# A change to a kernel

A Trainium2 kernel in Tile for eight cores. Each change is traced through the code before it is run; then its result is given, and at the end why.

## The inputs

From the reference program:

~~~python
kernel_name = 'mk_xattn_ffn_d2_seqx_r4_316195'
~~~

The reference program's inputs, by name, type and shape, before any split over the cores:

~~~text
x: bfloat16 [16, 112, 256]
ctx_1024: bfloat16 [16, 375, 256]
L0_xattn_Wq: bfloat16 [256, 256]
L0_xattn_bq: bfloat16 [256]
L0_xattn_Wk: bfloat16 [256, 256]
L0_xattn_bk: bfloat16 [256]
L0_xattn_Wv: bfloat16 [256, 256]
L0_xattn_bv: bfloat16 [256]
L0_xattn_Wo: bfloat16 [256, 256]
L0_xattn_bo: bfloat16 [256]
L0_ffn_classifier_weight: bfloat16 [40, 256]
L0_ffn_e_score_correction_bias: bfloat16 [40]
L0_ffn_gate_up_proj: bfloat16 [40, 256, 256]
L0_ffn_down_proj: bfloat16 [32, 256, 128]
L1_xattn_Wq: bfloat16 [256, 256]
L1_xattn_bq: bfloat16 [256]
L1_xattn_Wk: bfloat16 [256, 256]
L1_xattn_bk: bfloat16 [256]
L1_xattn_Wv: bfloat16 [256, 256]
L1_xattn_bv: bfloat16 [256]
L1_xattn_Wp: bfloat16 [256, 256]
L1_xattn_bp: bfloat16 [256]
L1_ffn_w_gate: bfloat16 [704, 256]
L1_ffn_w_up: bfloat16 [704, 256]
L1_ffn_w_down: bfloat16 [256, 704]
~~~

## The kernel

This version passes the check below.

~~~python
from concourse import bass, mybir
AF = mybir.ActivationFunctionType
OP = mybir.AluOpType
AX = mybir.AxisListType
BF = mybir.dt.bfloat16
F16 = mybir.dt.float16
F32 = mybir.dt.float32
F32R = mybir.dt.float32r
I32 = mybir.dt.int32
NT = 112
H = 256
NC = 384
NE = 32
FF = 704
MAGIC = 4194304.0
TIE = 1.0 + 2.0 ** -21
SHIFT = (2.0, 16.0)
def input_shard_spec():
    s = ("core_a", "core_b", "hbm")
    return {"x": (s, None, None), "ctx_1024": (s, None, None)}
def kernel(tc, ins, outs):
    nc = tc.nc
    V, S, G, T = nc.vector, nc.scalar, nc.gpsimd, nc.tensor
    out = outs[0]
    with (
        tc.sbuf_pool(name="cst", bufs=1) as cst,
        tc.sbuf_pool(name="wk", bufs=2) as wk,
        tc.sbuf_pool(name="wk3", bufs=2) as wk3,
        tc.tile_pool(name="ps_s", bufs=2, space=bass.MemoryType.PSUM) as ps_s,
        tc.tile_pool(name="ps_o", bufs=1, space=bass.MemoryType.PSUM) as ps_o,
        tc.tile_pool(name="ps_g", bufs=3, space=bass.MemoryType.PSUM) as ps_g,
        tc.tile_pool(name="ps_w", bufs=1, space=bass.MemoryType.PSUM) as ps_w,
        tc.tile_pool(name="ps_a", bufs=1, space=bass.MemoryType.PSUM) as ps_a,
    ):
        def ps(pool, dt=F32):
            n = 512 if dt in (F32, F32R) else 1024
            return pool.tile([128, n], dt, tag="t", name="ps")
        onesf = cst.tile([128, 128], F32, name="onesf")
        G.memset(onesf[:], 1.0)
        identf = cst.tile([128, 128], F32, name="identf")
        G.affine_select(out=identf[:], in_=onesf[:], compare_op=OP.is_equal, fill=0.0, base=0,
                        pattern=[[-1, 128]], channel_multiplier=1)
        ident = cst.tile([128, 128], F16, name="ident")
        V.tensor_copy(out=ident[:], in_=identf[:])
        identb = cst.tile([128, 128], BF, name="identb")
        V.tensor_copy(out=identb[:], in_=identf[:])
        mhalf = cst.tile([128, 1], F32, name="mhalf")
        V.memset(mhalf[:], -0.5)
        ma = cst.tile([128, 1], F32, name="ma")
        mb = cst.tile([128, 1], F32, name="mb")
        cmask = cst.tile([128, 1], F32, name="cmask")
        G.affine_select(out=ma[:], in_=onesf[:, 0:1], compare_op=OP.is_ge, fill=0.0, base=111,
                        pattern=[[0, 1]], channel_multiplier=-1)
        G.affine_select(out=mb[:], in_=onesf[:, 0:1], compare_op=OP.is_ge, fill=0.0, base=-121,
                        pattern=[[0, 1]], channel_multiplier=1)
        V.tensor_tensor(out=cmask[:], in0=ma[:], in1=mb[:], op=OP.add)
        pidx = cst.tile([128, 1], I32, name="pidx")
        G.iota(pidx[:], pattern=[[0, 1]], base=0, channel_multiplier=1)
        pand = cst.tile([128, 1], I32, name="pand")
        V.tensor_single_scalar(out=pand[:], in_=pidx[:], scalar=16, op=OP.bitwise_and)
        pf = cst.tile([128, 1], F32, name="pf")
        V.tensor_copy(out=pf[:], in_=pand[:])
        qmask = cst.tile([128, 2, 2], F32, name="qmask")
        for L, sc in ((0, 0.25), (1, -0.25)):
            V.tensor_scalar(out=qmask[:, L, 1:2], in0=pf[:], scalar1=sc / 16.0, scalar2=None, op0=OP.mult)
            V.tensor_scalar(out=qmask[:, L, 0:1], in0=pf[:], scalar1=-sc / 16.0, scalar2=sc, op0=OP.mult, op1=OP.add)
        selc = cst.tile([128, 32], F32, name="selc")
        G.tensor_tensor(out=selc[:], in0=identf[:, 0:32], in1=identf[:, 32:64], op=OP.add)
        sel = cst.tile([128, 32], F16, name="sel")
        G.tensor_copy(out=sel[:], in_=selc[:])
        x_in = []
        for b in range(2):
            t = cst.tile([NT, H], BF, name=f"xin{b}")
            nc.scalar.dma_start(out=t[:], in_=ins["x"][b])
            x_in.append(t)
        ctxT = cst.tile([128, 2, 2, NC], BF, name="ctxT")
        def ld_ctx(b):
            c = ins["ctx_1024"][b]
            nc.sync.dma_start_transpose(out=ctxT[:, :, b, 0:368], in_=c[0:368, :])
            nc.sync.dma_start_transpose(out=ctxT[:, :, b, 368:384], in_=c[359:375, :])
        wqT, wkT, woT = {}, {}, {}
        wvT = cst.tile([128, 2, 512], BF, name="wvT")
        def ld_w(dst, name):
            nc.sync.dma_start_transpose(out=dst, in_=ins[name][:, :])
        for L in range(2):
            wqT[L] = cst.tile([128, 2, H], BF, name=f"wqT{L}")
            wkT[L] = cst.tile([128, 2, H], BF, name=f"wkT{L}")
            woT[L] = cst.tile([128, 2, H], BF, name=f"woT{L}")
        p0, p1 = "L0_xattn_", "L1_xattn_"
        wnat = {}
        for n in (p0 + "Wk", p0 + "Wq", p0 + "Wv", p1 + "Wv", p0 + "Wo"):
            t = cst.tile([128, 2, H], BF, name="n_" + n)
            nc.scalar.dma_start(out=t[:], in_=ins[n].rearrange("(a p) h -> p a h", p=128))
            wnat[n] = t
        ld_ctx(0)
        ld_ctx(1)
        wcn = cst.tile([40, H], BF, name="wcn")
        nc.scalar.dma_start(out=wcn[:], in_=ins["L0_ffn_classifier_weight"][:, :])
        wcT = cst.tile([128, 2, 40], BF, name="wcT")
        bcol = cst.tile([128, 4, 2], BF, name="bcol")
        bqc = cst.tile([128, 4, 2], F32, name="bqc")
        bob = cst.tile([NT, 2, H], BF, name="bob")
        bof = [cst.tile([NT, H], F32, name=f"bof{L}") for L in range(2)]
        ebias = cst.tile([NT, 40], BF, name="ebias")
        def ld_bias():
            for i, n in enumerate((p0 + "bq", p0 + "bv", p1 + "bq", p1 + "bv")):
                G.dma_start(out=bcol[:, i, :], in_=ins[n].rearrange("(m p) -> p m", p=128))
            for i, n in enumerate((p0 + "bo", p1 + "bp")):
                G.dma_start(out=bob[:, i, :],
                                    in_=ins[n].rearrange("(o h) -> o h", o=1).broadcast_to([NT, H]))
            G.dma_start(
                out=ebias[:],
                in_=ins["L0_ffn_e_score_correction_bias"].rearrange("(o h) -> o h", o=1).broadcast_to([NT, 40]),
            )
            V.tensor_copy(out=bqc[:], in_=bcol[:])
        def out_bias(L, pool):
            p = ps(pool)
            for m in range(2):
                T.matmul(p[:NT, :H], bcol[:, 2 * L + 1, m:m + 1].broadcast_to([128, NT]), woT[L][:, m, :],
                         start=m == 0, stop=m == 1)
            V.tensor_tensor(out=bof[L][:], in0=p[:NT, :H], in1=bob[:, L, :], op=OP.add)
        fw = cst.tile([128, 4608], BF, name="fw")
        fw_g = fw[:, 0:1536].rearrange("p (a h) -> p a h", a=6)
        fw_u = fw[:, 1536:3072].rearrange("p (a h) -> p a h", a=6)
        fw_d = fw[:, 3072:4608].rearrange("p (a h) -> p a h", a=2)
        def ld_ffn():
            G.memset(fw_d[:, :, FF:768], 0.0)
            for t, n in ((fw_g, "L1_ffn_w_gate"), (fw_u, "L1_ffn_w_up")):
                G.memset(t[:, 5, :], 0.0)
                w = ins[n]
                nc.sync.dma_start(out=t[:, 0:5, :], in_=w[0:640, :].rearrange("(a p) h -> p a h", p=128))
                nc.sync.dma_start(out=t[0:64, 5, :], in_=w[640:704, :])
            nc.sync.dma_start(out=fw_d[:, :, 0:FF], in_=ins["L1_ffn_w_down"].rearrange("(a p) h -> p a h", p=128))
        gu = ins["L0_ffn_gate_up_proj"].rearrange("e i h -> (e i) h")
        dn = ins["L0_ffn_down_proj"].rearrange("e h i -> (e h) i")
        wgu, wdn = [], []
        for g in range(8):
            t = cst.tile([128, 2, 1024], BF, name=f"wgu{g}")
            nc.sync.dma_start_transpose(out=t[:], in_=gu[g * 1024:(g + 1) * 1024, :])
            wgu.append(t)
            t = cst.tile([128, 1, 1024], BF, name=f"wdn{g}")
            nc.sync.dma_start_transpose(out=t[:], in_=dn[g * 1024:(g + 1) * 1024, :])
            wdn.append(t)
            if g == 1:
                ld_w(wkT[1][:], p1 + "Wk")
                ld_w(wqT[1][:], p1 + "Wq")
                ld_w(woT[1][:], p1 + "Wp")
            if g == 3:
                ld_ffn()
        kT = {}
        vt = {}
        e_t = {}
        for L in range(2):
            for b in range(2):
                kT[L, b] = cst.tile([128, 2, NC], F32R if L == 0 else F16, name=f"kT{L}{b}")
        for b in range(2):
            v = cst.tile([128, 3, 32, 17], F16, name=f"v{b}")
            G.memset(v[:, 0:2, :, 16:17], 1.0)
            G.tensor_copy(out=v[:, 2, :, 16], in_=cmask[:].broadcast_to([128, 32]))
            vt[b] = v
        for b in range(2):
            t = cst.tile([128, 2, 12 * 224 + 16], BF, name=f"e{b}")
            G.memset(t[:, :, 12 * 224:], 0.0)
            e_t[b] = t
        whl = [cst.tile([NT, 128], F16, name=f"whl{b}") for b in range(2)]
        for b in range(2):
            V.memset(whl[b][:, 64:128], 0.0)
        def layernorm(x, sx, hl):
            st = wk.tile([NT, 6], F32, name="st" + sx, bufs=1)
            mv = wk.tile([NT, 2], F32, name="mv" + sx, bufs=1)
            rs = wk.tile([NT, 2], F32, name="rs" + sx, bufs=1)
            V.bn_stats(out=st[:], in_=x[:])
            V.bn_aggr(out=mv[:], in_=st[:])
            V.tensor_scalar(out=rs[:, 0:1], in0=mv[:, 1:2], scalar1=1e-5, scalar2=None, op0=OP.add)
            G.tensor_tensor(out=rs[:, 1:2], in0=rs[:, 0:1], in1=mhalf[:NT, :], op=OP.pow)
            xn = wk.tile([NT, H], F32, name="xn" + sx, bufs=1)
            xh = wk.tile([NT, 2, H], F16, name="xh" + sx, bufs=1)
            def norm(o):
                V.tensor_scalar(out=o, in0=x[:], scalar1=mv[:, 0:1], scalar2=rs[:, 1:2],
                                op0=OP.subtract, op1=OP.mult)
            if hl:
                norm(xh[:, 0, :])
            norm(xn[:])
            if hl:
                V.tensor_tensor(out=xh[:, 1, :], in0=xn[:], in1=xh[:, 0, :], op=OP.subtract)
            return xn, xh
        def transposed(src, pool, dt=F16, nb=4, dst=None):
            p = ps(pool, dt)
            for i in range(nb):
                T.transpose(p[:, i * NT:(i + 1) * NT], src[:, i * 128:(i + 1) * 128],
                            (ident if dt == F16 else identb)[:NT, :NT])
            V.tensor_copy(out=dst[:, 0:nb * NT], in_=p[:, 0:nb * NT])
        def pe_w(name, dst, eng):
            p = ps(ps_g, BF)
            pv = p[:, 0:512].rearrange("p (k r) -> p k r", k=2)
            for k in range(2):
                for a in range(2):
                    T.transpose(pv[:, k, a * 128:(a + 1) * 128], wnat[name][:, a, k * 128:(k + 1) * 128], identb[:])
            eng(out=dst, in_=pv)
        def pe_wc():
            p = ps(ps_w, BF)
            for k in range(2):
                T.transpose(p[:, k * 40:(k + 1) * 40], wcn[:, k * 128:(k + 1) * 128], identb[:40, :40])
            V.tensor_copy(out=wcT[:].rearrange("p k e -> p (k e)"), in_=p[:, 0:80])
        def kv_proj(L, b, pool):
            for m in range(2):
                p = ps(pool)
                for k in range(2):
                    T.matmul(p[:, :NC], wkT[L][:, k, m * 128:(m + 1) * 128], ctxT[:, k, b, :],
                             start=k == 0, stop=k == 1)
                S.copy(out=kT[L, b][:, m, :], in_=p[:, :NC])
                yield
        def v_proj(b, pool):
            for blk in range(3):
                p = ps(pool)
                for k in range(2):
                    T.matmul(p[:], ctxT[:, k, b, blk * 128:(blk + 1) * 128], wvT[:, k, :],
                             start=k == 0, stop=k == 1)
                src = p[:].rearrange("p (h d) -> p h d", d=16)
                if blk == 2:
                    S.activation(out=vt[b][:, blk, :, 0:16], in_=src, func=AF.Copy, scale=cmask[:])
                else:
                    V.tensor_copy(out=vt[b][:, blk, :, 0:16], in_=src)
                yield
        def attention(L, b, x, x_new, pool, pool_o):
            xn, xh = layernorm(x, f"a{b}", True)
            yield
            xb = wk.tile([NT, H], F32, name="xb")
            G.tensor_tensor(out=xb[:], in0=x[:], in1=bof[L][:], op=OP.add)
            xT = wk.tile([128, 4 * NT], F16, name="xT")
            transposed(xh[:].rearrange("p a h -> p (a h)"), pool, dst=xT)
            qp = wk.tile([128, 2, 2, NT], F32R if L == 0 else F16, name=f"qp{L}")
            pq = ps(pool)
            for m in range(2):
                o = pq[:, m * NT:(m + 1) * NT]
                for i in range(4):
                    T.matmul(o, wqT[L][:, i % 2, m * 128:(m + 1) * 128], xT[:, i * NT:(i + 1) * NT],
                             start=i == 0, stop=i == 3)
            for m in range(2):
                V.scalar_tensor_tensor(
                    out=qp[:, m], in0=pq[:, m * NT:(m + 1) * NT].unsqueeze(1).broadcast_to([128, 2, NT]),
                    scalar=bqc[:, 2 * L, m:m + 1], in1=qmask[:, L, :].unsqueeze(2).broadcast_to([128, 2, NT]),
                    op0=OP.add, op1=OP.mult)
            yield
            e = e_t[b][:].bitcast(F16) if L == 0 else e_t[b][:]
            ev = [e[:, m, 0:12 * 224].rearrange("p (j k c) -> p j k c", j=4, k=3) for m in range(2)]
            po = ps(pool_o)
            for jp in (1, 0):
                js = (2 * jp, 2 * jp + 1)
                for combo in (((0, 0), (0, 1)), ((1, 0), (1, 1)), ((0, 2), (1, 2))):
                    sp = {j: ps(pool) for j in js}
                    for i, (m, k) in enumerate(combo):
                        for j in js:
                            T.matmul(sp[j][:, i * 224:(i + 1) * 224],
                                     kT[L, b][32 * j:32 * j + 32, m, k * 128:(k + 1) * 128],
                                     qp[32 * j:32 * j + 32, m].rearrange("p a c -> p (a c)"),
                                     start=True, stop=True, tile_position=(32 * j, 0))
                    for j in js:
                        m0, k0 = combo[0]
                        if m0 == combo[1][0]:
                            dst = ev[m0][:, j, 0:2, :]
                        else:
                            c0 = (j * 3 + 2) * 224
                            dst = e[:, :, c0:c0 + 224]
                        S.activation(out=dst, in_=sp[j][:, 0:448].rearrange("p (k c) -> p k c", c=224),
                                     func=AF.Exp, bias=-SHIFT[L])
                for m in range(2):
                    for h in range(4 * jp, 4 * jp + 4):
                        j, par = h // 2, h % 2
                        hd = m * 8 + h
                        for k in range(3):
                            off = (j * 3 + k) * 224 + par * NT
                            T.matmul(po[:, hd * 17:(hd + 1) * 17], e[:, m, off:off + 128],
                                     vt[b][:, k, L * 16 + hd, :], start=k == 0, stop=k == 2)
                yield
            pov = po[:NT, 0:272].rearrange("p (h d) -> p h d", d=17)
            rz = wk.tile([NT, 16], F32, name="rz")
            V.reciprocal(out=rz[:], in_=pov[:, :, 16])
            on = wk.tile([NT, H], F32, name="on")
            oh = wk.tile([NT, 2, H], F16, name="oh")
            V.tensor_tensor(out=on[:].rearrange("p (h d) -> p h d", d=16), in0=pov[:, :, 0:16],
                            in1=rz[:].unsqueeze(2).broadcast_to([NT, 16, 16]), op=OP.mult)
            S.copy(out=oh[:, 0, :], in_=on[:])
            V.tensor_tensor(out=oh[:, 1, :], in0=on[:], in1=oh[:, 0, :], op=OP.subtract)
            oT = wk.tile([128, 4 * NT], F16, name="oT")
            transposed(oh[:].rearrange("p a h -> p (a h)"), pool, dst=oT)
            pw = ps(pool)
            for i in range(4):
                T.matmul(pw[:NT, :H], oT[:, i * NT:(i + 1) * NT], woT[L][:, i % 2, :], start=i == 0, stop=i == 3)
            V.tensor_tensor(out=x_new[:], in0=pw[:NT, :H], in1=xb[:], op=OP.add)
            yield
        anchors = []
        def moe(b, x, x_new):
            xn, xh = layernorm(x, "m", True)
            xT = wk.tile([128, 4 * NT], F16, name="mxT")
            transposed(xh[:].rearrange("p a h -> p (a h)"), ps_w, dst=xT)
            pl = ps(ps_w)
            for i in range(4):
                T.matmul(pl[:NT, :40], xT[:, i * NT:(i + 1) * NT], wcT[:, i % 2, :], start=i == 0, stop=i == 3)
            lg = wk.tile([NT, 40], F32, name="lg")
            V.tensor_copy(out=lg[:], in_=pl[:NT, 0:40])
            sm = wk.tile([NT, 8], F32, name="sm")
            V.tensor_reduce(out=sm[:, 0:1], in_=lg[:], axis=AX.X, op=OP.max, negate=True)
            ex = wk.tile([NT, 40], F32, name="ex")
            S.activation(out=ex[:], in_=lg[:], func=AF.Exp, bias=sm[:, 0:1], accum_out=sm[:, 1:2])
            V.reciprocal(out=sm[:, 2:3], in_=sm[:, 1:2])
            bs = wk.tile([NT, 40], F32, name="bs")
            V.scalar_tensor_tensor(out=bs[:], in0=ex[:], scalar=sm[:, 2:3], in1=ebias[:], op0=OP.mult, op1=OP.add)
            m8 = wk.tile([NT, 8], F32, name="m8")
            V.max(out=m8[:], in_=bs[:])
            V.memset(m8[:, 6:8], -3e38)
            mr = wk.tile([NT, 40], F32, name="mr")
            V.match_replace(out=mr[:], in_to_replace=m8[:], in_values=bs[:], imm_value=-1e30)
            V.tensor_tensor(out=mr[:], in0=mr[:], in1=bs[:], op=OP.is_lt)
            V.tensor_scalar(out=ex[:], in0=ex[:], scalar1=sm[:, 2:3], scalar2=1.25, op0=OP.mult, op1=OP.mult)
            w = wk.tile([NT, 40], F32, name="w")
            V.tensor_tensor(out=w[:], in0=ex[:], in1=mr[:], op=OP.mult)
            V.tensor_copy(out=whl[b][:, 0:32], in_=w[:, 0:32])
            V.tensor_tensor(out=whl[b][:, 32:64], in0=w[:, 0:32], in1=whl[b][:, 0:32], op=OP.subtract)
            V.tensor_reduce(out=sm[:, 3:4], in_=w[:, 32:40], axis=AX.X, op=OP.add)
            V.tensor_scalar(out=sm[:, 3:4], in0=sm[:, 3:4], scalar1=2.0, scalar2=None, op0=OP.mult)
            pt = ps(ps_w, F16)
            T.transpose(pt[:, :NT], whl[b][:], ident[:NT, :NT])
            wT = wk.tile([128, NT], F16, name="wT")
            V.tensor_copy(out=wT[:], in_=pt[:, :NT])
            base = wk.tile([NT, H], F32, name="base")
            V.scalar_tensor_tensor(out=base[:], in0=xn[:], scalar=sm[:, 3:4], in1=x[:], op0=OP.mult, op1=OP.add)
            yield
            acc = ps(ps_a)
            pend = None
            def down(g, hh, hl):
                for e in range(4):
                    for i, t in enumerate((hh, hl)):
                        T.matmul(acc[:NT, :H], t[:, e * NT:(e + 1) * NT], wdn[g][:, 0, e * 256:(e + 1) * 256],
                                 start=g == 0 and e == 0 and i == 0, stop=g == 7 and e == 3 and i == 1)
            for g in range(8):
                pg, pu, pw = ps(ps_g), ps(ps_g), ps(ps_w)
                for u, p in ((0, pg), (1, pu)):
                    for e in range(4):
                        c = e * 256 + u * 128
                        for i in range(4):
                            T.matmul(p[:, e * NT:(e + 1) * NT], wgu[g][:, i % 2, c:c + 128],
                                     xT[:, i * NT:(i + 1) * NT], start=i == 0, stop=i == 3)
                for e in range(4):
                    T.matmul(pw[:, e * NT:(e + 1) * NT], sel[:, g * 4 + e:g * 4 + e + 1].broadcast_to([128, 128]), wT[:], start=True, stop=True)
                n = 4 * NT
                sg = wk3.tile([128, n], F32, name="sg")
                S.activation(out=sg[:], in_=pg[:, :n], func=AF.Tanh, scale=0.5)
                t0 = wk3.tile([128, n], F32, name="t0")
                V.scalar_tensor_tensor(out=t0[:], in0=sg[:], scalar=1.0, in1=pg[:, :n], op0=OP.add, op1=OP.mult)
                V.tensor_tensor(out=t0[:], in0=t0[:], in1=pu[:, :n], op=OP.mult)
                h = wk3.tile([128, n], F32, name="h")
                hi = V.tensor_tensor(out=h[:], in0=t0[:], in1=pw[:, :n], op=OP.mult)
                if b == 0:
                    anchors.append(hi)
                hh = wk3.tile([128, n], F16, name="hh")
                S.copy(out=hh[:], in_=h[:])
                hl = wk3.tile([128, n], F16, name="hl")
                G.tensor_tensor(out=hl[:], in0=h[:], in1=hh[:], op=OP.subtract)
                if pend:
                    down(*pend)
                pend = (g, hh, hl)
                yield
            down(*pend)
            V.tensor_tensor(out=x_new[:], in0=acc[:NT, :H], in1=base[:], op=OP.add)
            yield
        def fq(src, dst, P, nb, pool, M, sx):
            n = nb * 16
            def b3(t):
                return t.rearrange("p (a c) -> p a c", c=16)
            am = pool.tile([P, nb], F32, name="fq_am" + sx)
            V.tensor_reduce(out=am[:], in_=b3(src), axis=AX.X, op=OP.max, apply_absolute_value=True)
            sc = pool.tile([P, nb], F32, name="fq_sc" + sx)
            V.tensor_scalar(out=sc[:], in0=am[:], scalar1=TIE / 6.0, scalar2=1e-12, op0=OP.mult, op1=OP.max)
            iv = pool.tile([P, nb], F32, name="fq_iv" + sx)
            V.reciprocal(out=iv[:], in_=sc[:])
            y = pool.tile([P, n], F32, name="fq_y" + sx)
            M.tensor_tensor(out=b3(y[:]), in0=b3(src), in1=iv[:].unsqueeze(2).broadcast_to([P, nb, 16]), op=OP.mult)
            u = pool.tile([P, n], F32, name="fq_u" + sx)
            S.activation(out=u[:], in_=y[:], func=AF.Abs, scale=MAGIC)
            V.scalar_tensor_tensor(out=y[:], in0=u[:], scalar=1.25 * MAGIC, in1=y[:], op0=OP.max, op1=OP.add)
            V.scalar_tensor_tensor(out=y[:], in0=u[:], scalar=1.25 * MAGIC, in1=y[:], op0=OP.max, op1=OP.subtract)
            V.tensor_scalar(out=sc[:], in0=am[:], scalar1=-1.0 / 6.0, scalar2=-1e-12, op0=OP.mult, op1=OP.min)
            M.tensor_tensor(out=b3(dst), in0=b3(y[:]), in1=sc[:].unsqueeze(2).broadcast_to([P, nb, 16]), op=OP.mult)
        fgT = cst.tile([128, 2, 768], F16, name="fgT")
        fuT = cst.tile([128, 2, 768], F16, name="fuT")
        fdT = cst.tile([128, 6, H], BF, name="fdT")
        def ffn_weights():
            at = iter(anchors)
            for t, dT in ((fw_g, fgT), (fw_u, fuT)):
                q = t.bitcast(F16)
                for a in range(0, 6, 2):
                    with tc.issue_after(next(at).ins):
                        fq(t[:, a:a + 2, :].rearrange("p a h -> p (a h)"),
                           q[:, a:a + 2, :].rearrange("p a h -> p (a h)"), 128, 32, wk, G, "w")
                    for i in (a, a + 1):
                        nc.sync.dma_start_transpose(out=dT[:, :, i * 128:(i + 1) * 128], in_=q[:, i, :])
            q = fw_d
            for a in range(2):
                with tc.issue_after(next(at).ins):
                    for c in range(2):
                        fq(fw_d[:, a, c * 352:(c + 1) * 352], q[:, a, c * 352:(c + 1) * 352], 128, 22, wk, G, "w")
                nc.sync.dma_start_transpose(out=fdT[:, :, a * 128:(a + 1) * 128], in_=q[:, a, :])
        mine = cst.tile([NT, 2, H], BF, name="mine")
        def ffn(b, x, pools):
            xn, _ = layernorm(x, "f", False)
            xq = wk.tile([NT, H], F16, name="xq")
            fq(xn[:], xq[:], NT, 16, wk, V, "f")
            xT = wk.tile([128, 2 * NT], F16, name="fxT")
            transposed(xq[:], ps_s, nb=2, dst=xT)
            yield
            hq = wk.tile([NT, 768], BF, name="hq")
            V.memset(hq[:, FF:768], 0.0)
            for c in range(2):
                pp = []
                for wT_ in (fgT, fuT):
                    p = ps(pools[c])
                    for k in range(2):
                        T.matmul(p[:NT, :352], xT[:, k * NT:(k + 1) * NT], wT_[:, k, c * 352:(c + 1) * 352],
                                 start=k == 0, stop=k == 1)
                    pp.append(p)
                sg = wk.tile([NT, 352], F32, name="fsg")
                S.activation(out=sg[:], in_=pp[0][:NT, :352], func=AF.Tanh, scale=0.5)
                h = wk.tile([NT, 352], F32, name="fh")
                V.scalar_tensor_tensor(out=sg[:], in0=sg[:], scalar=1.0, in1=pp[0][:NT, :352],
                                       op0=OP.add, op1=OP.mult)
                V.scalar_tensor_tensor(out=h[:], in0=sg[:], scalar=0.5, in1=pp[1][:NT, :352],
                                       op0=OP.mult, op1=OP.mult)
                fq(h[:], hq[:, c * 352:(c + 1) * 352], NT, 22, wk, V, "f")
            yield
            hT = wk.tile([128, 6 * NT], BF, name="hT")
            transposed(hq[:], ps_s, dt=BF, nb=6, dst=hT)
            pd = ps(ps_s)
            for k in range(6):
                T.matmul(pd[:NT, :H], hT[:, k * NT:(k + 1) * NT], fdT[:, k, :], start=k == 0, stop=k == 5)
            V.tensor_tensor(out=mine[:, b, :], in0=pd[:NT, :H], in1=x[:], op=OP.add)
            yield
        def run(*gens):
            gens = list(gens)
            while gens:
                for g in list(gens):
                    try:
                        next(g)
                    except StopIteration:
                        gens.remove(g)
        xs = {(i, b): cst.tile([NT, H], F32, name=f"x{i}{b}") for i in range(1, 4) for b in range(2)}
        a0 = [attention(0, 0, x_in[0], xs[1, 0], ps_g, ps_o), attention(0, 1, x_in[1], xs[1, 1], ps_s, ps_a)]
        for g in a0:
            next(g)
        ld_bias()
        pe_w(p0 + "Wk", wkT[0][:], V.tensor_copy)
        pe_w(p0 + "Wq", wqT[0][:], S.copy)
        run(kv_proj(0, 0, ps_g))
        pe_w(p0 + "Wv", wvT[:, :, 0:256], V.tensor_copy)
        pe_w(p1 + "Wv", wvT[:, :, 256:512], S.copy)
        run(v_proj(0, ps_s))
        pe_w(p0 + "Wo", woT[0][:], V.tensor_copy)
        run(kv_proj(0, 1, ps_s))
        out_bias(0, ps_w)
        run(a0[0])
        run(v_proj(1, ps_s))
        run(a0[1])
        pe_wc()
        run(kv_proj(1, 0, ps_w), kv_proj(1, 1, ps_w))
        out_bias(1, ps_w)
        run(moe(0, xs[1, 0], xs[2, 0]))
        run(attention(1, 0, xs[2, 0], xs[3, 0], ps_s, ps_o))
        run(moe(1, xs[1, 1], xs[2, 1]))
        ffn_weights()
        run(ffn(0, xs[3, 0], (ps_s, ps_s)))
        run(attention(1, 1, xs[2, 1], xs[3, 1], ps_s, ps_o))
        run(ffn(1, xs[3, 1], (ps_s, ps_g)))
        every = fw[:NT, 0:4096].rearrange("p (r f) -> p r f", r=8)
        with tc.collective(replica_groups=[list(range(8))], shared_outs=[every], sems=1) as cc:
            (recv,) = cc.sems
            cc.remote_dma_broadcast_einops(every, mine[:].rearrange("p a h -> p (a h)"), remote_sem=recv,
                                           repeat="R p f -> S p R f")
            cc.wait_inc(recv, 16, acquire=[every])
        ov = out.rearrange("(r b) t h -> t r b h", b=2)
        ev = every.rearrange("p r (b h) -> p r b h", b=2)
        nc.sync.dma_start(out=ov, in_=ev)
~~~

## The check

Each version is built for the chip and then run in the instruction-level simulator with its race detector on. The run must end, and the outputs must be finite and agree with the reference within bounds. A version can fail by a data race, a semaphore race, a deadlock, NaN or inf, wrong values, a read of memory that it has not written, or a refusal by the build. The simulator fills memory that was never written with NaN and refuses most reads of bytes that still belong to an earlier tile. Tile gives a tile its slot at its first write; tiles of one tag take their slots in the order in which the code first writes them, while other ready work may be reordered; a deadlock over slots is found when the kernel is built. The race detector takes semaphore waits and drains, with what follows from them, as order. Queue order serves between TensorE's matmuls and transposes, except in the row-tile case below; on another engine it does not order a compute instruction's write after an earlier compute instruction's read, whatever the distance. It also counts as data races, when nothing orders them, two engines on one PSUM bank and 32-partition quadrant, reads included; two matmuls from different row tiles of one tiling mode into one bank and quadrant; and two Pool instructions in which different Q7 cores both read or both write the same 16 partitions, the cores being counted from each operand's start partition. A wait on an engine's compute instruction covers its earlier compute instructions. Most reads of SBUF or PSUM bytes last written under another tensor's name are refused, padding included.

## Change 1, to the kernel above

~~~diff
--- before.py
+++ after.py
@@ -17,7 +17,8 @@
 SHIFT = (2.0, 16.0)
 def input_shard_spec():
     s = ("core_a", "core_b", "hbm")
-    return {"x": (s, None, None), "ctx_1024": (s, None, None)}
+    return {"x": (s, None, None), "ctx_1024": (s, None, None),
+            "L1_ffn_w_gate": (s, None), "L1_ffn_w_up": (s, None), "L1_ffn_w_down": (s, None)}
 def kernel(tc, ins, outs):
     nc = tc.nc
     V, S, G, T = nc.vector, nc.scalar, nc.gpsimd, nc.tensor
@@ -62,7 +63,7 @@
         V.tensor_copy(out=pf[:], in_=pand[:])
         qmask = cst.tile([128, 2, 2], F32, name="qmask")
         for L, sc in ((0, 0.25), (1, -0.25)):
-            V.tensor_scalar(out=qmask[:, L, 1:2], in0=pf[:], scalar1=sc / 16.0, scalar2=None, op0=OP.mult)
+            last_const = V.tensor_scalar(out=qmask[:, L, 1:2], in0=pf[:], scalar1=sc / 16.0, scalar2=None, op0=OP.mult)
             V.tensor_scalar(out=qmask[:, L, 0:1], in0=pf[:], scalar1=-sc / 16.0, scalar2=sc, op0=OP.mult, op1=OP.add)
         selc = cst.tile([128, 32], F32, name="selc")
         G.tensor_tensor(out=selc[:], in0=identf[:, 0:32], in1=identf[:, 32:64], op=OP.add)
@@ -97,6 +98,13 @@
         wcn = cst.tile([40, H], BF, name="wcn")
         nc.scalar.dma_start(out=wcn[:], in_=ins["L0_ffn_classifier_weight"][:, :])
         wcT = cst.tile([128, 2, 40], BF, name="wcT")
+        fw_n = cst.tile([88, 2, H], BF, name="fw_n")
+        fw_d = cst.tile([128, 176], BF, name="fw_d")
+        def ld_ffn():
+            nc.scalar.dma_start(out=fw_n[:, 0, :], in_=ins["L1_ffn_w_gate"][:, :])
+            nc.scalar.dma_start(out=fw_n[:, 1, :], in_=ins["L1_ffn_w_up"][:, :])
+            nc.scalar.dma_start(out=fw_d[:], in_=ins["L1_ffn_w_down"][:, :].flatten().rearrange("(p f) -> p f", p=128))
+        ld_ffn()
         bcol = cst.tile([128, 4, 2], BF, name="bcol")
         bqc = cst.tile([128, 4, 2], F32, name="bqc")
         bob = cst.tile([NT, 2, H], BF, name="bob")
@@ -104,7 +112,7 @@
         ebias = cst.tile([NT, 40], BF, name="ebias")
         def ld_bias():
             for i, n in enumerate((p0 + "bq", p0 + "bv", p1 + "bq", p1 + "bv")):
-                G.dma_start(out=bcol[:, i, :], in_=ins[n].rearrange("(m p) -> p m", p=128))
+                (nc.scalar if i == 0 else G).dma_start(out=bcol[:, i, :], in_=ins[n].rearrange("(m p) -> p m", p=128))
             for i, n in enumerate((p0 + "bo", p1 + "bp")):
                 G.dma_start(out=bob[:, i, :],
                                     in_=ins[n].rearrange("(o h) -> o h", o=1).broadcast_to([NT, H]))
@@ -119,18 +127,6 @@
                 T.matmul(p[:NT, :H], bcol[:, 2 * L + 1, m:m + 1].broadcast_to([128, NT]), woT[L][:, m, :],
                          start=m == 0, stop=m == 1)
             V.tensor_tensor(out=bof[L][:], in0=p[:NT, :H], in1=bob[:, L, :], op=OP.add)
-        fw = cst.tile([128, 4608], BF, name="fw")
-        fw_g = fw[:, 0:1536].rearrange("p (a h) -> p a h", a=6)
-        fw_u = fw[:, 1536:3072].rearrange("p (a h) -> p a h", a=6)
-        fw_d = fw[:, 3072:4608].rearrange("p (a h) -> p a h", a=2)
-        def ld_ffn():
-            G.memset(fw_d[:, :, FF:768], 0.0)
-            for t, n in ((fw_g, "L1_ffn_w_gate"), (fw_u, "L1_ffn_w_up")):
-                G.memset(t[:, 5, :], 0.0)
-                w = ins[n]
-                nc.sync.dma_start(out=t[:, 0:5, :], in_=w[0:640, :].rearrange("(a p) h -> p a h", p=128))
-                nc.sync.dma_start(out=t[0:64, 5, :], in_=w[640:704, :])
-            nc.sync.dma_start(out=fw_d[:, :, 0:FF], in_=ins["L1_ffn_w_down"].rearrange("(a p) h -> p a h", p=128))
         gu = ins["L0_ffn_gate_up_proj"].rearrange("e i h -> (e i) h")
         dn = ins["L0_ffn_down_proj"].rearrange("e h i -> (e h) i")
         wgu, wdn = [], []
@@ -145,8 +141,6 @@
                 ld_w(wkT[1][:], p1 + "Wk")
                 ld_w(wqT[1][:], p1 + "Wq")
                 ld_w(woT[1][:], p1 + "Wp")
-            if g == 3:
-                ld_ffn()
         kT = {}
         vt = {}
         e_t = {}
@@ -155,8 +149,8 @@
                 kT[L, b] = cst.tile([128, 2, NC], F32R if L == 0 else F16, name=f"kT{L}{b}")
         for b in range(2):
             v = cst.tile([128, 3, 32, 17], F16, name=f"v{b}")
-            G.memset(v[:, 0:2, :, 16:17], 1.0)
-            G.tensor_copy(out=v[:, 2, :, 16], in_=cmask[:].broadcast_to([128, 32]))
+            V.memset(v[:, 0:2, :, 16:17], 1.0)
+            V.tensor_copy(out=v[:, 2, :, 16], in_=cmask[:].broadcast_to([128, 32]))
             vt[b] = v
         for b in range(2):
             t = cst.tile([128, 2, 12 * 224 + 16], BF, name=f"e{b}")
@@ -245,9 +239,18 @@
             e = e_t[b][:].bitcast(F16) if L == 0 else e_t[b][:]
             ev = [e[:, m, 0:12 * 224].rearrange("p (j k c) -> p j k c", j=4, k=3) for m in range(2)]
             po = ps(pool_o)
+            def av(jp):
+                for m in range(2):
+                    for h in range(4 * jp, 4 * jp + 4):
+                        j, par = h // 2, h % 2
+                        hd = m * 8 + h
+                        for k in range(3):
+                            off = (j * 3 + k) * 224 + par * NT
+                            T.matmul(po[:, hd * 17:(hd + 1) * 17], e[:, m, off:off + 128],
+                                     vt[b][:, k, L * 16 + hd, :], start=k == 0, stop=k == 2)
             for jp in (1, 0):
                 js = (2 * jp, 2 * jp + 1)
-                for combo in (((0, 0), (0, 1)), ((1, 0), (1, 1)), ((0, 2), (1, 2))):
+                for ci, combo in enumerate((((0, 0), (0, 1)), ((1, 0), (1, 1)), ((0, 2), (1, 2)))):
                     sp = {j: ps(pool) for j in js}
                     for i, (m, k) in enumerate(combo):
                         for j in js:
@@ -264,15 +267,10 @@
                             dst = e[:, :, c0:c0 + 224]
                         S.activation(out=dst, in_=sp[j][:, 0:448].rearrange("p (k c) -> p k c", c=224),
                                      func=AF.Exp, bias=-SHIFT[L])
-                for m in range(2):
-                    for h in range(4 * jp, 4 * jp + 4):
-                        j, par = h // 2, h % 2
-                        hd = m * 8 + h
-                        for k in range(3):
-                            off = (j * 3 + k) * 224 + par * NT
-                            T.matmul(po[:, hd * 17:(hd + 1) * 17], e[:, m, off:off + 128],
-                                     vt[b][:, k, L * 16 + hd, :], start=k == 0, stop=k == 2)
-                yield
+                    if jp == 0 and ci == 1:
+                        av(1)
+            av(0)
+            yield
             pov = po[:NT, 0:272].rearrange("p (h d) -> p h d", d=17)
             rz = wk.tile([NT, 16], F32, name="rz")
             V.reciprocal(out=rz[:], in_=pov[:, :, 16])
@@ -291,40 +289,41 @@
             yield
         anchors = []
         def moe(b, x, x_new):
-            xn, xh = layernorm(x, "m", True)
-            xT = wk.tile([128, 4 * NT], F16, name="mxT")
-            transposed(xh[:].rearrange("p a h -> p (a h)"), ps_w, dst=xT)
-            pl = ps(ps_w)
-            for i in range(4):
-                T.matmul(pl[:NT, :40], xT[:, i * NT:(i + 1) * NT], wcT[:, i % 2, :], start=i == 0, stop=i == 3)
-            lg = wk.tile([NT, 40], F32, name="lg")
-            V.tensor_copy(out=lg[:], in_=pl[:NT, 0:40])
-            sm = wk.tile([NT, 8], F32, name="sm")
-            V.tensor_reduce(out=sm[:, 0:1], in_=lg[:], axis=AX.X, op=OP.max, negate=True)
-            ex = wk.tile([NT, 40], F32, name="ex")
-            S.activation(out=ex[:], in_=lg[:], func=AF.Exp, bias=sm[:, 0:1], accum_out=sm[:, 1:2])
-            V.reciprocal(out=sm[:, 2:3], in_=sm[:, 1:2])
-            bs = wk.tile([NT, 40], F32, name="bs")
-            V.scalar_tensor_tensor(out=bs[:], in0=ex[:], scalar=sm[:, 2:3], in1=ebias[:], op0=OP.mult, op1=OP.add)
-            m8 = wk.tile([NT, 8], F32, name="m8")
-            V.max(out=m8[:], in_=bs[:])
-            V.memset(m8[:, 6:8], -3e38)
-            mr = wk.tile([NT, 40], F32, name="mr")
-            V.match_replace(out=mr[:], in_to_replace=m8[:], in_values=bs[:], imm_value=-1e30)
-            V.tensor_tensor(out=mr[:], in0=mr[:], in1=bs[:], op=OP.is_lt)
-            V.tensor_scalar(out=ex[:], in0=ex[:], scalar1=sm[:, 2:3], scalar2=1.25, op0=OP.mult, op1=OP.mult)
-            w = wk.tile([NT, 40], F32, name="w")
-            V.tensor_tensor(out=w[:], in0=ex[:], in1=mr[:], op=OP.mult)
-            V.tensor_copy(out=whl[b][:, 0:32], in_=w[:, 0:32])
-            V.tensor_tensor(out=whl[b][:, 32:64], in0=w[:, 0:32], in1=whl[b][:, 0:32], op=OP.subtract)
-            V.tensor_reduce(out=sm[:, 3:4], in_=w[:, 32:40], axis=AX.X, op=OP.add)
-            V.tensor_scalar(out=sm[:, 3:4], in0=sm[:, 3:4], scalar1=2.0, scalar2=None, op0=OP.mult)
-            pt = ps(ps_w, F16)
-            T.transpose(pt[:, :NT], whl[b][:], ident[:NT, :NT])
-            wT = wk.tile([128, NT], F16, name="wT")
-            V.tensor_copy(out=wT[:], in_=pt[:, :NT])
-            base = wk.tile([NT, H], F32, name="base")
-            V.scalar_tensor_tensor(out=base[:], in0=xn[:], scalar=sm[:, 3:4], in1=x[:], op0=OP.mult, op1=OP.add)
+            with tc.high_priority():
+                xn, xh = layernorm(x, "m", True)
+                xT = wk.tile([128, 4 * NT], F16, name="mxT")
+                transposed(xh[:].rearrange("p a h -> p (a h)"), ps_w, dst=xT)
+                pl = ps(ps_w)
+                for i in range(4):
+                    T.matmul(pl[:NT, :40], xT[:, i * NT:(i + 1) * NT], wcT[:, i % 2, :], start=i == 0, stop=i == 3)
+                lg = wk.tile([NT, 40], F32, name="lg")
+                V.tensor_copy(out=lg[:], in_=pl[:NT, 0:40])
+                sm = wk.tile([NT, 8], F32, name="sm")
+                V.tensor_reduce(out=sm[:, 0:1], in_=lg[:], axis=AX.X, op=OP.max, negate=True)
+                ex = wk.tile([NT, 40], F32, name="ex")
+                S.activation(out=ex[:], in_=lg[:], func=AF.Exp, bias=sm[:, 0:1], accum_out=sm[:, 1:2])
+                V.reciprocal(out=sm[:, 2:3], in_=sm[:, 1:2])
+                bs = wk.tile([NT, 40], F32, name="bs")
+                V.scalar_tensor_tensor(out=bs[:], in0=ex[:], scalar=sm[:, 2:3], in1=ebias[:], op0=OP.mult, op1=OP.add)
+                m8 = wk.tile([NT, 8], F32, name="m8")
+                V.max(out=m8[:], in_=bs[:])
+                V.memset(m8[:, 6:8], -3e38)
+                mr = wk.tile([NT, 40], F32, name="mr")
+                V.match_replace(out=mr[:], in_to_replace=m8[:], in_values=bs[:], imm_value=-1e30)
+                V.tensor_tensor(out=mr[:], in0=mr[:], in1=bs[:], op=OP.is_lt)
+                V.tensor_scalar(out=ex[:], in0=ex[:], scalar1=sm[:, 2:3], scalar2=1.25, op0=OP.mult, op1=OP.mult)
+                w = wk.tile([NT, 40], F32, name="w")
+                V.tensor_tensor(out=w[:], in0=ex[:], in1=mr[:], op=OP.mult)
+                V.tensor_copy(out=whl[b][:, 0:32], in_=w[:, 0:32])
+                V.tensor_tensor(out=whl[b][:, 32:64], in0=w[:, 0:32], in1=whl[b][:, 0:32], op=OP.subtract)
+                V.tensor_reduce(out=sm[:, 3:4], in_=w[:, 32:40], axis=AX.X, op=OP.add)
+                V.tensor_scalar(out=sm[:, 3:4], in0=sm[:, 3:4], scalar1=2.0, scalar2=None, op0=OP.mult)
+                pt = ps(ps_w, F16)
+                T.transpose(pt[:, :NT], whl[b][:], ident[:NT, :NT])
+                wT = wk.tile([128, NT], F16, name="wT")
+                V.tensor_copy(out=wT[:], in_=pt[:, :NT])
+                base = wk.tile([NT, H], F32, name="base")
+                V.scalar_tensor_tensor(out=base[:], in0=xn[:], scalar=sm[:, 3:4], in1=x[:], op0=OP.mult, op1=OP.add)
             yield
             acc = ps(ps_a)
             pend = None
@@ -382,25 +381,35 @@
             V.scalar_tensor_tensor(out=y[:], in0=u[:], scalar=1.25 * MAGIC, in1=y[:], op0=OP.max, op1=OP.subtract)
             V.tensor_scalar(out=sc[:], in0=am[:], scalar1=-1.0 / 6.0, scalar2=-1e-12, op0=OP.mult, op1=OP.min)
             M.tensor_tensor(out=b3(dst), in0=b3(y[:]), in1=sc[:].unsqueeze(2).broadcast_to([P, nb, 16]), op=OP.mult)
-        fgT = cst.tile([128, 2, 768], F16, name="fgT")
-        fuT = cst.tile([128, 2, 768], F16, name="fuT")
-        fdT = cst.tile([128, 6, H], BF, name="fdT")
+        wmine = cst.tile([128, 544], BF, name="wmine")
+        wall = cst.tile([128, 8, 544], BF, name="wall")
+        fT = [wall[:, :, u * 176:(u + 1) * 176].bitcast(F16).rearrange("p r (k c) -> p k r c", k=2) for u in range(2)]
+        fdT = wall[:, :, 352:544].rearrange("p r (c h) -> p c r h", c=6)
         def ffn_weights():
-            at = iter(anchors)
-            for t, dT in ((fw_g, fgT), (fw_u, fuT)):
-                q = t.bitcast(F16)
-                for a in range(0, 6, 2):
-                    with tc.issue_after(next(at).ins):
-                        fq(t[:, a:a + 2, :].rearrange("p a h -> p (a h)"),
-                           q[:, a:a + 2, :].rearrange("p a h -> p (a h)"), 128, 32, wk, G, "w")
-                    for i in (a, a + 1):
-                        nc.sync.dma_start_transpose(out=dT[:, :, i * 128:(i + 1) * 128], in_=q[:, i, :])
-            q = fw_d
-            for a in range(2):
-                with tc.issue_after(next(at).ins):
-                    for c in range(2):
-                        fq(fw_d[:, a, c * 352:(c + 1) * 352], q[:, a, c * 352:(c + 1) * 352], 128, 22, wk, G, "w")
-                nc.sync.dma_start_transpose(out=fdT[:, :, a * 128:(a + 1) * 128], in_=q[:, a, :])
+            qn = cst.tile([88, 2, H], F16, name="qn")
+            fq(fw_n[:].rearrange("p a h -> p (a h)"), qn[:].rearrange("p a h -> p (a h)"), 88, 32, wk, G, "w")
+            qd = cst.tile([128, 176], BF, name="qd")
+            fq(fw_d[:], qd[:], 128, 11, wk, G, "w")
+            dn_ = cst.tile([32, 768], BF, name="qdn")
+            G.memset(dn_[:, FF:768], 0.0)
+            nc.scalar.dma_start(out=dn_[:, 0:FF].rearrange("p (q f) -> p q f", q=4),
+                                in_=qd[:].rearrange("(p q) f -> p q f", q=4))
+            p = ps(ps_w, F16)
+            for u in range(2):
+                for k in range(2):
+                    c = (u * 2 + k) * 88
+                    T.transpose(p[:, c:c + 88], qn[:, u, k * 128:(k + 1) * 128], ident[:88, :88])
+            V.tensor_copy(out=wmine[:, 0:352].bitcast(F16), in_=p[:, 0:352])
+            p = ps(ps_w, BF)
+            for c in range(6):
+                T.transpose(p[:, c * 32:(c + 1) * 32], dn_[:, c * 128:(c + 1) * 128], identb[:32, :32])
+            V.tensor_copy(out=wmine[:, 352:544], in_=p[:, 0:192])
+        def ffn_gather():
+            G.tensor_copy(out=wall[:, 0, 0:1], in_=wdn[7][:, 0, 0:1])
+            with tc.collective(replica_groups=[list(range(8))], shared_outs=[wall[:]], sems=1) as cc:
+                (recv,) = cc.sems
+                cc.remote_dma_broadcast_einops(wall[:], wmine[:], remote_sem=recv, repeat="R p f -> S p R f")
+                cc.wait_inc(recv, 16, acquire=[wall[:]])
         mine = cst.tile([NT, 2, H], BF, name="mine")
         def ffn(b, x, pools):
             xn, _ = layernorm(x, "f", False)
@@ -413,10 +422,10 @@
             V.memset(hq[:, FF:768], 0.0)
             for c in range(2):
                 pp = []
-                for wT_ in (fgT, fuT):
+                for wT_ in fT:
                     p = ps(pools[c])
                     for k in range(2):
-                        T.matmul(p[:NT, :352], xT[:, k * NT:(k + 1) * NT], wT_[:, k, c * 352:(c + 1) * 352],
+                        T.matmul(p[:NT, :352], xT[:, k * NT:(k + 1) * NT], wT_[:, k, c * 4:(c + 1) * 4, :],
                                  start=k == 0, stop=k == 1)
                     pp.append(p)
                 sg = wk.tile([NT, 352], F32, name="fsg")
@@ -445,8 +454,9 @@
                         gens.remove(g)
         xs = {(i, b): cst.tile([NT, H], F32, name=f"x{i}{b}") for i in range(1, 4) for b in range(2)}
         a0 = [attention(0, 0, x_in[0], xs[1, 0], ps_g, ps_o), attention(0, 1, x_in[1], xs[1, 1], ps_s, ps_a)]
-        for g in a0:
-            next(g)
+        with tc.issue_after(last_const.ins):
+            for g in a0:
+                next(g)
         ld_bias()
         pe_w(p0 + "Wk", wkT[0][:], V.tensor_copy)
         pe_w(p0 + "Wq", wqT[0][:], S.copy)
@@ -456,6 +466,7 @@
         run(v_proj(0, ps_s))
         pe_w(p0 + "Wo", woT[0][:], V.tensor_copy)
         run(kv_proj(0, 1, ps_s))
+        ffn_weights()
         out_bias(0, ps_w)
         run(a0[0])
         run(v_proj(1, ps_s))
@@ -463,14 +474,15 @@
         pe_wc()
         run(kv_proj(1, 0, ps_w), kv_proj(1, 1, ps_w))
         out_bias(1, ps_w)
+        ffn_gather()
         run(moe(0, xs[1, 0], xs[2, 0]))
         run(attention(1, 0, xs[2, 0], xs[3, 0], ps_s, ps_o))
         run(moe(1, xs[1, 1], xs[2, 1]))
-        ffn_weights()
         run(ffn(0, xs[3, 0], (ps_s, ps_s)))
         run(attention(1, 1, xs[2, 1], xs[3, 1], ps_s, ps_o))
         run(ffn(1, xs[3, 1], (ps_s, ps_g)))
-        every = fw[:NT, 0:4096].rearrange("p (r f) -> p r f", r=8)
+        every_t = cst.tile([NT, 8, 2 * H], BF, name="every")
+        every = every_t[:]
         with tc.collective(replica_groups=[list(range(8))], shared_outs=[every], sems=1) as cc:
             (recv,) = cc.sems
             cc.remote_dma_broadcast_einops(every, mine[:].rearrange("p a h -> p (a h)"), remote_sem=recv,
~~~

### Trace

1. Hunks in order.
 - Shard spec: the three L1 FFN weights are split over eight cores, giving [88,256], [88,256] and [32,704].
 - `last_const` names a VectorE constant instruction.
 - New `fw_n` [88,2,256] and `fw_d` [128,176], loaded on the scalar queue. One bias load moves to scalar. The old `fw` and its loads go.
 - The ones and mask columns of `v` move from Pool to VectorE.
 - Attention: the AV matmuls become `av(jp)`; one yield goes.
 - The MoE front is wrapped in `tc.high_priority()`.
 - `wmine`, `wall`, `qn`, `qd`, `qdn` replace `fgT`, `fuT`, `fdT`. `ffn_weights` uses PE transposes into `ps_w`; `ffn_gather` adds a collective.
 - FFN moving operands become views of `wall`. `issue_after(last_const.ins)` wraps the first `next(g)`. Calls move; `every` gets its own tile.

2. Shards. 704/8 = 88 rows and 256/8 = 32 rows. The down shard holds 32·704 = 22528 = 128·176 elements, so partition 4p+q of `fw_d` holds row p, columns 176q to 176q+175. Quantisation groups are 16 wide: 176 = 11·16 and 256 = 16·16. Blocks therefore stay inside rows. This closes.

3. `last_const`. It needs only `pf`, made from `iota` before it. The first attention step's VectorE work is the layernorm, which nothing before `last_const` needs. No cycle arises.

4. `v` columns. VectorE writes `v[:, 0:2, :, 16:17]` and `v[:, 2, :, 16]`; `v_proj` writes 0:16. Together they cover the 17 columns. `cmask` is complete earlier on VectorE, and Tile supplies the wait.

5. Attention. Does `av(1)` read unwritten `e`? It is called at jp=0, ci=1, after all three combos of jp=1. It reads j=2 and j=3.
 - The largest offset is (3·3+2)·224+112 = 2576, to 2704, ending in the 16 zeroed columns.
 - For j=2, k=2, par=1 the last 16 columns are j=3, k=0, already written.
 - `av(0)` follows combo 3 of jp=0; its j=1, k=2 read spills 16 columns into j=2, written by jp=1.
 Each head finishes k=0,1,2 before the next `start`, so a cleared written-bit never meets an open group in `po`. The row-tiled score matmuls use other banks. This closes.

6. Priority block. Its tiles and `ps_w` first writes keep code order: transpose, logits, `pt`, then each `pw`. None needs a later tile. `xnm` with one buffer is last read by `base` inside the block. This closes without a cycle.

7. `fq` calls. The first has P=88, nb=32, n=512; the second P=128, nb=11, n=176. Same tags, largest size unchanged. Pool operands all start at partition 0, so Q7 cores match partitions between instructions.

8. The new SBUF-to-SBUF DMA: `out=dn_[:, 0:FF].rearrange("p (q f) -> p q f", q=4)`, `in_=qd[:].rearrange("(p q) f -> p q f", q=4)`.
 - Destination: dim 0 is 32 partitions; q steps 176 elements inside the row. That is legal.
 - Source: row is 176 elements, so the pattern is [[4·176, 32], [176, 4], [1, 176]]. Dim 0 steps four partitions; the q dimension steps one whole partition.
 Is a partition step in a later dimension honoured? The Trainium skill's DMA page says an SBUF-side pattern whose non-leading dimension steps whole partitions builds and runs but mis-addresses. The partition comes from dim 0 only, and later steps run inside that partition's row.
 - p=0,q=0 reads partition 0, elements 0..175, right.
 - p=0,q=1 reads partition 0, elements 176..351, past `qd`'s 352-byte row.
 - p=16,q=2 reads partition 64 at element 352, again outside.
 - p=31,q=3 reads partition 124 at element 528, outside.
 Three of the four q pieces per row lie after `qd`, in bytes of another tile or never written. The two inner source dims form no contiguous run within a partition. The destination cannot merge its p and q dims, since its p is a partition and its q is not. No exemption by a shape register appears here. This stands as a finding on every schedule, wherever the address is taken as the chip takes it; a flat reading of the pattern would give the intended bytes.

9. PE transposes. Four [88,128] inputs give [128,88] at columns 0, 88, 176, 264 of an F16 bank: 352 columns, 704 bytes. Six [32,128] inputs give 192 columns. Both have even counts and 4-byte-aligned starts. `wmine` gets 0:352 and 352:544, so all 544 columns are written. `dn_[:, FF:768]` is zeroed.

10. `wall` views. Column u·176+k·88+c matches `"p r (k c) -> p k r c"`. `c*4:(c+1)*4` covers four ranks of 88 = 352 features. `fdT[:, k, :]` is [128,8,32] = 256 columns in rank order. Types pair F16 with F16 and BF with BF. The maths closes.

11. Gather. The `G.tensor_copy` into `wall` reads `wdn[7]`, tying the collective behind the last weight transpose. The wait is `cc.wait_inc(recv, 16, acquire=[wall[:]])`, the form of the final exchange. FFN reads of `wall` follow the acquire. `every_t` is a fresh tile filled by all eight ranks; only its NT rows are read.

12. Space.
 - Removed: 9216+3072+3072+3072 = 18432 bytes.
 - Added: 1024+352+1088+8704+1024+352+1536+8192 = 22272.
 - The rest of `cst` is 117504, so `cst` is 139776.
 - `wk` single-buffered tiles: 8576. Double-buffered: 2·(7616+3008+4480+3104+6656) = 49728.
 - `wk3`: 2·7168 = 14336.
 The total is 212416 against about 208 KiB. It fits by about 400 bytes, counting the `xhf` tile that is never written.

13. PSUM order. `ffn_weights` takes `ps_w` twice before `out_bias(0, ps_w)`. Its inputs are DMA, VectorE, ScalarE and Pool work not dependent on `bof`. No cycle.

14. Weighing. Attention, layouts, gather and space close. The one fault standing is the `qd` source in step 8, met early, before the gather. The forecast is a read outside `qd`, of another tile's or unwritten bytes. The residual doubt is whether the pattern is taken flat, in which case the version passes; refusal at build is a lesser possibility.

Verdict before the run: it reads memory that it has not written, or goes out of bounds (chance of passing: 45 in 100).

### Result

The version read memory that it had not written, or went out of bounds.

~~~text
concourse.bass_interp.WorkerFailure: Worker process crashed during simulation: 1 (exit code 1), 2 (exit code 1), 3 (exit code 1), 4 (exit code 1), 5 (exit code 1), 6 (exit code 1), 7 (exit code 1), 8 (exit code 1)
Worker 1 raised ValueError: qd_356: access pattern [[704, 32], [1, 704]] at element offset 0, with 2-byte elements, spans bytes [0, 1408) of each partition, counted from the tensor's first byte there, but the tensor's bytes there are [0, 352). On trn2 a run past the end does not wrap into the next partition: it lands on whatever is allocated after the tensor in the same one. Keep the access inside the tensor, or allocate one tensor that covers the whole range
(The other workers' errors are in this exception's `raised`, and on stderr.)
~~~

## Trying a fix

Step 8 found this: `qd`'s source pattern, its q and f dims merged, is the message's [[704, 32], [1, 704]], 1408 bytes against the row's 352. A repair must keep q out of the in-partition dims; storing piece q on partitions 32q to 32q+31 gives plain partition slices.

~~~diff
--- before.py
+++ after.py
@@ -104,5 +104,7 @@
             nc.scalar.dma_start(out=fw_n[:, 0, :], in_=ins["L1_ffn_w_gate"][:, :])
             nc.scalar.dma_start(out=fw_n[:, 1, :], in_=ins["L1_ffn_w_up"][:, :])
-            nc.scalar.dma_start(out=fw_d[:], in_=ins["L1_ffn_w_down"][:, :].flatten().rearrange("(p f) -> p f", p=128))
+            for q in range(4):
+                nc.scalar.dma_start(out=fw_d[q * 32:(q + 1) * 32, :],
+                                    in_=ins["L1_ffn_w_down"][:, q * 176:(q + 1) * 176])
         ld_ffn()
         bcol = cst.tile([128, 4, 2], BF, name="bcol")
@@ -393,6 +395,6 @@
             dn_ = cst.tile([32, 768], BF, name="qdn")
             G.memset(dn_[:, FF:768], 0.0)
-            nc.scalar.dma_start(out=dn_[:, 0:FF].rearrange("p (q f) -> p q f", q=4),
-                                in_=qd[:].rearrange("(p q) f -> p q f", q=4))
+            for q in range(4):
+                nc.scalar.dma_start(out=dn_[:, q * 176:(q + 1) * 176], in_=qd[q * 32:(q + 1) * 32, :])
             p = ps(ps_w, F16)
             for u in range(2):
~~~

Four loads fill all 128 partitions of `fw_d`; four copies fill columns 0 to 703 of `dn_`, each inside a 176-element row. Blocks of 16 stay whole, so the quantised values are unchanged, and no tile grows. The remaining risk is what the early stop hid: the new gather's ordering and the second exchange into `every_t`. The trace finds both sound, so a pass is likelier than not. Chance of passing: 75 in 100.

The patched version passed the check.

The run confirms that the patched version passes the check; it was not run on a chip. The patch cures the fault: no source dim after dim 0 now steps a partition, and the new load and copies agree on the layout. It gives up one load and one copy for four of each, and nothing else of the change. The load could likely stay if copy q took every fourth partition from q through dim 0. Neither hunk was tested alone.

## Why change 1 failed

The rule that decides the case is in the message and in the Trainium skill's DMA rules: an SBUF operand takes its partition from dim 0 alone, and a run past the row's end stays in that partition.

On a chip (not run), by that rule, three of the four quarters of each `dn_` row would come from bytes after `qd`, corrupting the down weights.

Before the change there was no such SBUF-to-SBUF copy; the blocking of the down weight was done on the DRAM side.

The trace in hindsight. Step 8 decided it, with the right DMA and the right rule.

One sentence in step 8 is false: "The two inner source dims form no contiguous run within a partition". q steps 176 and f counts 176, so they merge into one run. Its read positions at elements 176, 352 and 528 are right.

The step 12 sums recount correctly: 18432 removed, 22272 added, 212416 in total against about 208 KiB.

The result settles step 14's doubt. The simulator does not take the pattern flat, and the build did not refuse it. The failing run says nothing about the gather, the attention order or the `wall` views; the patched version keeps them unchanged and passed.

To carry over. When a change adds an access to an SBUF operand whose dims after the first may step whole partitions, such as `(p q) f -> p q f` here, write out its strides and compare what those later dims reach with the tile's bytes per partition. Partitions can be folded into a row with separate copies through dim 0, or by blocking on the DRAM side; either way the layout of the load must match.
